# Three-branch sparse attention with gating, output projection, residual and feed-forward

A Trainium2 kernel in raw Bass, and a series of changes to it. Each change is traced through the code, then its result is given.

For each of `B` = 8 batches the kernel normalises and projects 8 tiles of 128 tokens, applies rotary factors, and splits queries, keys and values into bf16 parts so that TensorE products keep high precision. Attention then runs per tile in `NU` = 4 units of 4 heads over own and previous window rows plus compressed and selected columns, and VectorE combines the three branches with gates. While batch b + 1 is projected, batch b passes through the output projection, the residual and the feed-forward step. Every engine has its own instruction stream, and counting semaphores order them; `done(eng, s, n)` waits for `n + 1`. Many views share memory: `parts` and the probability buffers lie in `shared`, and `v_tile` and `v_prev` lie in `rest`.

## The inputs

The reference program's inputs, by name, type and shape:

~~~text
L0_attn_x: float32 [8, 1024, 256]
L0_attn_Wq: float32 [256, 256]
L0_attn_Wk: float32 [256, 256]
L0_attn_Wv: float32 [256, 256]
L0_attn_Wo: float32 [256, 256]
L0_attn_bo: float32 [256]
L0_attn_wk_comp: float32 [16]
L0_attn_wv_comp: float32 [16]
L0_attn_pe: float32 [16, 256]
L0_attn_Wg: float32 [256, 3]
L0_attn_bg: float32 [3]
L0_ffn_CB: float32 [256, 256]
L0_ffn_SCB: float32 [256]
L0_ffn_bias: float32 [256]
~~~

## The kernel

This version passes the check below. Parts that the changes do not touch are left out, as marked.

~~~python
import numpy as np
import concourse.bass as bass
from concourse import mybir
from contextlib import ExitStack
F32 = mybir.dt.float32
BF16 = mybir.dt.bfloat16
F16 = mybir.dt.float16
U32 = mybir.dt.uint32
ALU = mybir.AluOpType
ACT = mybir.ActivationFunctionType
AX = mybir.AxisListType
ds = bass.ds
P = 128
B, S, D = 8, 1024, 256
H, HD = 16, 16
T = S // P
PAIRS = T // 2
DC = D // P
NB = S // 16
NSEL = 16
WIN = 64
NCS = NB + NSEL
KW = P + WIN
U = 4
NU = H // U
VC = HD + 1
V_COLS = (slice(0, VC), slice(VC, VC + HD), slice(VC + HD, VC + 2 * HD))
VPC = VC + 2 * HD
EARLY, LATE = slice(0, H - U), slice(H - U, H)
OC = 3 * VC
NP1 = 3 * D + 3
Q_PARTS = (0, 0, 0, 1, 1, 2)
K_PARTS = (0, 1, 2, 0, 1, 0)
NSLOT = len(Q_PARTS)
KR_ROWS = NSLOT * HD
MASKED = -1e30
LEAST = 1e29
EPS = 1e-5
P_BIAS = 11 * float(np.log(2.0))
# ... lines 40 to 42 left out
    def bits(a):
        return (np.ascontiguousarray(a, np.float32).view(np.uint32) >> 16).astype(np.uint16)
# ... lines 45 to 98 left out
def build(nc, x, Wq, Wk, Wv, Wo, bo, wk_comp, wv_comp, pe_, Wg, bg, CB, SCB, bias, consts, out):
    ctx = ExitStack()
    with ctx:
        def sb(name, shape, dt=F32):
            return ctx.enter_context(nc.sbuf_tensor(name, shape, dt))
        def sem(name):
            return ctx.enter_context(nc.semaphore(name))
# ... lines 106 to 146 left out
        xnT = sb("xnT", [P, 2, DC, P])
        qk = sb("qk", [P, 2, 2 * D])
        rope_s = sb("rope_s", [P, 2, 2 * D])
        roped = sb("roped", [P, 2, 2 * D])
        rest = sb("rest", [P, 2, 4, P])
        shared = sb("shared", [P, 6144])
        parts = shared[:, 0:3 * 4 * P].bitcast(BF16).rearrange("p (a c s) -> p a c s", a=3, c=4)
        taken = [0]
        def part_of_shared(rows, *shape):
            n = int(np.prod(shape))
            a = shared[0:rows, taken[0]:taken[0] + n]
            taken[0] += n
            names = "abc"[:len(shape)]
            return a.rearrange(f"p ({' '.join(names)}) -> p {' '.join(names)}", **dict(zip(names, shape)))
        k_tok = sb("k_tok", [P, T, D])
        attn = k_tok
        q_sums = sb("q_sums", [P, T, 2])
        values = sb("values", [P, T, D])
        v_rest = sb("v_rest", [P, T, D])
        v_parts = sb("v_parts", [P, T, H, VPC], BF16)
        gate = sb("gate", [P, T, 3])
        q_stack = sb("q_stack", [KR_ROWS, H, S], BF16)
# ... lines 169 to 188 left out
        neg_parts = sb("neg_parts", [P, 3, 3, H], BF16)
        block_of = shared[:, 6144 - T * NCS:].rearrange("p (t n) -> p t n", t=T)
        p_own = part_of_shared(P, 2, U * P)
        p_cs = part_of_shared(NCS, 2, U * P)
        p_before = part_of_shared(WIN, 2, U * WIN)
        weighted = part_of_shared(P, 8, 3, HD)
        halves = lambda a: a.bitcast(F16).rearrange("p (s a k) -> p s a k", s=2, a=2)
        own_parts = halves(qk[:].rearrange("p u n -> p (u n)"))
        csp_parts = halves(roped[0:NCS].rearrange("p u n -> p (u n)"))
        before_parts = rope_s[:, 0, 0:U * WIN].bitcast(F16).rearrange("p (s k) -> p s k", s=2)
        rest_b = rest[:].rearrange("p u c q -> p (u c q)").bitcast(BF16)
        v_tile = rest_b[:, 0:H * VPC].rearrange("p (h v) -> p h v", h=H)
        v_prev = rest_b[:, H * VPC:2 * H * VPC].rearrange("p (h v) -> p h v", h=H)
        den = sb("den", [P, H, 3])
        den_inv = sb("den_inv", [P, H, 3])
        weight = sb("weight", [P, H, 3])
        taken[0] = 3072
        x1 = part_of_shared(P, 2, D)
        x1b = part_of_shared(P, 2, D)
# ... lines 208 to 214 left out
        ps = ctx.enter_context(nc.psum_tensor("ps", [P, 8, 512], F32))
        part_dram = nc.dram_tensor("part_dram", [3, 2, H, HD, S], BF16).ap()
        cs_dram = nc.dram_tensor("cs_dram", [3, H, HD, NCS], BF16).ap()
# ... lines 218 to 317 left out
        def shaped(dst, src):
            if len(dst.shape) == 3:
                src = src.rearrange("p (a b) -> p a b", a=dst.shape[1])
            elif len(dst.shape) == 4:
                src = src.rearrange("p (a b c) -> p a b c", a=dst.shape[1], b=dst.shape[2])
            return src
# ... lines 324 to 336 left out
        def done(eng, s, n):
            eng.wait_ge(s, n + 1)
        def settled(eng):
            eng.sem_inc(s_settled, 1)
        class Tile:
            def __init__(self, t, slot, pair, alone, first_two):
                self.t, self.u, self.i = t, slot, pair
                self.alone = alone
                self.first_two = first_two
                self.last = isinstance(t, int) and t == T - 1
        def qk_bank(k):
            return 0 if k.last else 3
        def known(t):
            return Tile(t, t % 2, t // 2, t == 0, t < 2)
        def over_tiles(eng, step):
            step(known(0), known(1), None, None)
            step(known(1), known(2), known(0), None)
            step(known(2), known(3), known(1), known(0))
            with eng.Fori(1, PAIRS - 1) as i:
                c, d, e, f, g = (Tile(i * 2 + k, k % 2, i + k // 2, False, False) for k in range(-1, 4))
                step(e, f, d, c)
                step(f, g, e, d)
            step(known(T - 1), None, known(T - 2), known(T - 3))
        def x_tiles(b):
            return x[ds(b, 1)].rearrange("a (t p) d -> p (a t) d", p=P)
        cs_places = ((slice(0, NB), 0), (slice(NB, NCS), VC))
        block = ctx.enter_context(nc.Block())
        @block.sync
        def _(sp):
# ... lines 366 to 368 left out
            def next_residual(b, i):
                for u in range(2):
                    done(sp, s_x1, b * T + i * 2 + u)
                    settled(sp)
                    sp.wait_ge(s_xr[u], (b * (PAIRS + 1) + i + 1) * 16)
                    settled(sp)
                    t = ((i + 1) % PAIRS) * 2 + u
                    sp.dma_start(x_res[:, u], x[ds(b, 1), t * P:(t + 1) * P].rearrange("a p d -> p (a d)")).then_inc(s_xr[u], 16)
            def store(b, i):
                for u in range(2):
                    t = i * 2 + u
                    done(sp, s_y, b * T + t)
                    settled(sp)
                    sp.dma_start(out[ds(b, 1), t * P:(t + 1) * P].rearrange("a p d -> p (a d)"), y[:, u]).then_inc(s_out[u], 16)
            def parts_out(b, i):
                done(sp, s_lo, b * T + i * 2 + 1)
                settled(sp)
                for part in range(3):
                    sp.dma_start(
                        part_dram[part, :, :, :, i * 2 * P:(i + 1) * 2 * P].rearrange("w (g h) d s -> (h d) (w g) s", g=2),
                        parts[:, part],
                    ).then_inc(s_part_out, 16)
            def stacks_in(b, half):
                sp.wait_ge(s_part_out, (b * PAIRS + half * 2 + 2) * 48)
                settled(sp)
                cols = slice(half * 4 * P, (half + 1) * 4 * P)
                for slot in range(NSLOT):
                    rows = slice(slot * HD, slot * HD + HD)
                    sp.dma_start(q_stack[rows, :, cols], part_dram[Q_PARTS[slot], 0, :, :, cols].rearrange("h d s -> d h s")).then_inc(s_stack, 16)
                    sp.dma_start(k_stack[rows, :, half * 4 * P + WIN:(half + 1) * 4 * P + WIN],
                                 part_dram[K_PARTS[slot], 1, :, :, cols].rearrange("h d s -> d h s")).then_inc(s_stack, 16)
            def side_pass(ob, pb):
                for i in range(PAIRS):
                    if ob is not None:
                        next_residual(ob, i)
                    if pb is not None and i == 2:
                        stacks_in(pb, 0)
                    if ob is not None:
                        store(ob, i)
                    if pb is not None:
                        parts_out(pb, i)
                if pb is not None:
                    stacks_in(pb, 1)
            def side_attention(b, last):
                done(sp, s_ckp, b)
                for g in range(2):
                    sp.dma_start(cs_dram[:, 8 * g:8 * g + 8].rearrange("a h d n -> (h d) a n"),
                                 ck_parts[:, :, g, :]).then_inc(s_cs_out, 16)
                sp.wait_ge(s_cs_out, (b + 1) * 32)
                for slot in range(NSLOT):
                    sp.dma_start(cs_stack[slot * HD:slot * HD + HD], cs_dram[K_PARTS[slot]].rearrange("h d n -> d h n")).then_inc(s_cs_in, 16)
                done(sp, s_vlo, b)
                for hs, loaded in ((EARLY, s_vt[0]), (LATE, s_vt[1])):
                    sp.dma_start(v_tile[:, hs], v_parts[:, 0, hs]).then_inc(loaded, 16)
                    for rows in (slice(0, WIN), slice(WIN, P)):
                        sp.dma_start(v_prev[rows, hs], v_parts[WIN:P, T - 1, hs]).then_inc(loaded, 16)
                if not last:
                    done(sp, s_xused, b)
                    settled(sp)
                    sp.wait_ge(s_x, (b + 1) * 16)
                    settled(sp)
                    sp.dma_start(x_in[:], x_tiles(b + 1)).then_inc(s_x, 16)
                for u in range(2):
                    sp.dma_start(x_res[:, u], x[ds(b, 1), u * P:(u + 1) * P].rearrange("a p d -> p (a d)")).then_inc(s_xr[u], 16)
                with sp.Fori(1, T) as t:
                    for hs, loaded, left in ((EARLY, s_vt[0], 1), (LATE, s_vt[1], 0)):
                        sp.wait_ge(s_pv, (b * T + t) * NU - left)
                        settled(sp)
                        sp.wait_ge(loaded, (b * T + t) * 48)
                        settled(sp)
                        sp.dma_start(v_tile[:, hs], v_parts[:, ds(t, 1), hs].rearrange("p a h d -> p (a h) d")).then_inc(loaded, 16)
                        for rows in (slice(0, WIN), slice(WIN, P)):
                            sp.dma_start(v_prev[rows, hs], v_parts[WIN:P, ds(t - 1, 1), hs].rearrange("p a h d -> p (a h) d")).then_inc(loaded, 16)
            side_pass(None, 0)
            with sp.Fori(0, B - 1) as b:
                side_attention(b, False)
                side_pass(b, b + 1)
                for u in range(2):
                    sp.wait_ge(s_xr[u], (b + 1) * (PAIRS + 1) * 16)
                settled(sp)
            side_attention(B - 1, True)
            side_pass(B - 1, None)
            sp.wait_ge(s_x, B * 16)
            for u in range(2):
                sp.wait_ge(s_out[u], B * PAIRS * 16)
                sp.wait_ge(s_xr[u], B * (PAIRS + 1) * 16)
        @block.tensor
        def _(pe):
# ... lines 457 to 466 left out
            def turned(bank, src, waited_by):
                for c in range(DC):
                    last = pe.transpose(ps[:, bank, c * P:(c + 1) * P], src[:, c * P:(c + 1) * P], ident_f[:])
                last.then_inc(waited_by, 1)
            def turn_xn(b, k):
                n = b * T + k.t
                done(pe, s_xn, n)
                if not k.alone:
                    pe.wait_ge(s_xt, n)
                turned(0, xn[:, k.u], s_xt_ps)
# ... lines 477 to 486 left out
            def turn_qk(b, k):
                n = b * T + k.t
                done(pe, s_rope, n)
                if not k.alone and not k.last:
                    pe.wait_ge(s_rest1, n)
                for c in range(4):
                    last = pe.transpose(ps[:, qk_bank(k), c * P:(c + 1) * P], roped[:, k.u, c * P:(c + 1) * P], ident_f[:])
                last.then_inc(s_qkt, 1)
            def turn_attn(b, k):
                n = b * T + k.t
                done(pe, s_at, n)
                if not k.alone:
                    pe.wait_ge(s_atT, n)
                turned(4, attn_t, s_at_ps)
            def project_out(b, k):
                n = b * T + k.t
                done(pe, s_atT, n)
                if not k.alone:
                    pe.wait_ge(s_x1, n)
                for c in range(DC):
                    last = pe.matmul(ps[:, 5, 0:D], attnT[:, c, :], w_out[:, c, :], start=c == 0, stop=c == DC - 1)
                last.then_inc(s_wo, 1)
            def turn_x2n(b, k):
                n = b * T + k.t
                done(pe, s_x2n, n)
                if not k.alone:
                    pe.wait_ge(s_x2t, n)
                turned(6, x2n, s_x2t_ps)
            def feed_forward(b, k):
                n = b * T + k.t
                done(pe, s_x2t, n)
                if not k.alone:
                    pe.wait_ge(s_ffs, n)
                for c in range(DC):
                    last = pe.matmul(ps[:, 7, 0:D], x2nT[:, c, :], w_ffn[:, c, :], start=c == 0, stop=c == DC - 1)
                last.then_inc(s_ffn, 1)
# ... lines 523 to 546 left out
            def selection(b):
                done(pe, s_ktok, b * T + T - 1)
                done(pe, s_rest1, b * T + T - 1)
                done(pe, s_vg, b * T + T - 1)
                done(pe, s_ck, b)
                done(pe, s_qsum, b)
                for g in range(2):
                    last = pe.matmul(ps[0:1, 1, 0:NB], q_sum[:, g:g + 1], ck[:, g, 0:NB], start=g == 0, stop=g == 1)
                last.then_inc(s_imp_ps, 1)
                done(pe, s_top, b * 4 + 3)
                pe.matmul(ps[:, 2, 0:2], ones[0:1, :], sel_start[0:1, 0:2], start=True, stop=True)
                for j in range(2):
                    last = pe.matmul(ps[:, 2, 2:3], sel_rows[0:1, j, :], sel_start[0:1, j:j + 1], start=j == 0, stop=j == 1)
                last.then_inc(s_start_ps, 1)
                done(pe, s_onehot, b * 2 + 1)
                for g in range(2):
                    for t in range(T):
                        last = pe.matmul(ps[:, 4, g * NSEL:(g + 1) * NSEL], k_tok[:, t, g * P:(g + 1) * P], gather[:, t, NB:NCS], start=t == 0, stop=t == T - 1)
                last.then_inc(s_selk_ps, 1)
                pe.wait_ge(s_stack, (b * 2 + 1) * NSLOT * 2 * 16)
                done(pe, s_start, b)
                first_window_scores(b)
                for t in range(T):
                    pe.matmul(ps[0:NCS, 5, 0:D], gather[:, t, :], values[:, t, :], start=t == 0, stop=False)
                pe.matmul(ps[0:NCS, 5, 0:D], wv_rows, pe_sb, start=False, stop=True).then_inc(s_sel_ps, 1)
# ... lines 572 to 592 left out
            def row_scores(b, t, c):
# ... lines 594 to 606 left out
                pe.matmul(ps[:, 2, 0:U * NCS].rearrange("p (h k) -> p h k", h=U), ident_b[:],
                          cs_mask[:, ds(t, 1), :].broadcast_to([P, U, NCS]), start=False, stop=True, skip_group_check=True).then_inc(s_a, 1)
            def maxima(b, t):
                done(pe, s_neg, (b * T + t) * 5 + 4)
                settled(pe)
                w = ps[0:48, 2, 0:64].bitcast(BF16)
                cs = ps[0:96, 2, 64:128].bitcast(BF16)
                pe.transpose(w, neg_parts[:, 0].rearrange("p a h -> p (a h)"), ident_b[:])
                pe.transpose(cs, neg_parts[:, 1:3].rearrange("p r a h -> p (r a h)"), ident_b[:]).then_inc(s_mt_ps, 1)
            def column_scores(b, t, c, first):
# ... lines 617 to 632 left out
                pe.matmul(ps[0:NCS, 4, :].rearrange("p (h k) -> p h k", h=U), ident_b[:, 0:NCS],
                          cs_mask_cols[:, ds(t * P, P)].unsqueeze(1).broadcast_to([P, U, P]), start=False, stop=True, skip_group_check=True).then_inc(s_b, 1)
                if not first:
                    pe.wait_ge(s_exp, k * 3)
                for hh, h in enumerate(hs):
                    before = ps[0:WIN, 5, hh * WIN:(hh + 1) * WIN]
                    pe.matmul(before, k_stack[:, h, ds(t * P, WIN)], q_stack[:, h, ds(t * P, WIN)], start=hh == 0, stop=False, skip_group_check=True)
                    last = pe.matmul(before, pick_w[:, h, P:KW], rows_w[:, ds(t * P, WIN)], start=False, stop=True, skip_group_check=True)
                last.then_inc(s_b, 1)
            def with_values(b, t, c, first):
                n = b * T + t
                if c == 0:
                    pe.wait_ge(s_vt[0], (n + 1) * 48)
                if c == NU - 1:
                    pe.wait_ge(s_vt[1], (n + 1) * 48)
                if c % 2 == 0 and not first:
                    pe.wait_ge(s_wtd, n * 2 - 1 + c // 2)
                s = c % 2
                heads = [(hh, c * U + hh, ps[:, 6 + c // 2, ((c * U + hh) % 8) * OC:((c * U + hh) % 8 + 1) * OC]) for hh in range(U)]
                products = [(0, 0), (0, 1), (0, 2), (1, 0), (1, 1)]
                done(pe, s_low, (n * NU + c) * 2)
                for hh, h, o in heads:
                    for pp, vp in products:
                        w = VC if vp == 0 else HD
                        pe.matmul(o[:, 0:w], own_parts[:, s, pp, hh * P:(hh + 1) * P], v_tile[:, h, V_COLS[vp]],
                                  start=h % 8 == 0 and (pp, vp) == (0, 0), stop=False, skip_group_check=True)
                done(pe, s_low_cs, n * NU + c)
                if first and c == 0:
                    done(pe, s_cvlo, b * 2 + 1)
                for hh, h, o in heads:
                    for pp, vp in products:
                        pe.matmul(o[:, VC:OC], csp_parts[:, s, pp, hh * P:(hh + 1) * P], cs_parts[:, h, vp, :], start=False, stop=True, skip_group_check=True)
                done(pe, s_low, (n * NU + c) * 2 + 1)
                settled(pe)
                for hh, h, o in heads:
                    for vp, rows in ((0, P), (1, P), (2, WIN)):
                        w = VC if vp == 0 else HD
                        last = pe.matmul(o[0:WIN, 0:w], before_parts[0:rows, s, hh * WIN:(hh + 1) * WIN], v_prev[0:rows, h, V_COLS[vp]],
                                         start=False, stop=True, skip_group_check=True)
                last.then_inc(s_pv, 1)
            def tile(b, t, first, ahead):
                n = b * T + t
                for c in range(NU):
                    if ahead:
                        row_scores(b, t + 1, c)
                    if c == 0:
                        pe.wait_ge(s_mt, 2 * (n + 1))
                    column_scores(b, t, c, first and c == 0)
                    if c:
                        with_values(b, t, c - 1, first)
                    elif not first:
                        with_values(b, t - 1, NU - 1, False)
                if ahead:
                    maxima(b, t + 1)
# ... lines 687 to 708 left out
        def _(act):
            def copy(o, i):
                return act.activation(o, i, ACT.Copy)
            def chunks(a):
                return a.rearrange("p (c q) -> p c q", c=DC)
            def copy_attention(b, k):
                copy(attn_t, attn[:, ds(k.t, 1), :].rearrange("p a d -> p (a d)")).then_inc(s_at, 1)
            def projections_and_output(ob, pb):
                def step(k, after, before, older):
                    if pb is not None:
                        n = pb * T + k.t
                        done(act, s_xt_ps, n)
                        copy(xnT[:, k.u], chunks(ps[:, 0, 0:D])).then_inc(s_xt, 1)
                    if ob is not None:
                        n = ob * T + k.t
                        done(act, s_at_ps, n)
                        if not k.alone:
                            act.wait_ge(s_wo, n)
                        copy(attnT, chunks(ps[:, 4, 0:D])).then_inc(s_atT, 1)
                    if pb is not None:
                        if older:
# ... lines 730 to 732 left out
                        if not k.first_two:
                            act.wait_ge(s_rc, n - 1)
                            act.wait_ge(s_rs, n - 1)
                        copy(qk[:, k.u], ps[:, 1, :]).then_inc(s_qk, 1)
                        copy(values[:, ds(k.t, 1), :].rearrange("p a d -> p (a d)"), ps[:, 2, 0:D])
                        copy(gate[:, ds(k.t, 1), :].rearrange("p a c -> p (a c)"), ps[:, 2, D:D + 3]).then_inc(s_vg, 1)
                    if ob is not None:
                        if before:
# ... lines 741 to 745 left out
                def turn_copied(b, k):
                    n = b * T + k.t
                    done(act, s_x2t_ps, n)
                    if not k.alone:
                        act.wait_ge(s_ffn, n)
                    copy(x2nT, chunks(ps[:, 6, 0:D])).then_inc(s_x2t, 1)
                def high(ob, pb, k):
                    n = pb * T + k.t
                    done(act, s_rope, n)
                    if ob is not None:
                        done(act, s_at, ob * T + k.t)
                    copy(k_tok[:, ds(k.t, 1), :].rearrange("p a d -> p (a d)"), roped[:, k.u, D:2 * D]).then_inc(s_ktok, 1)
                    done(act, s_qkt, n)
                    if not k.first_two:
                        act.wait_ge(s_part_out, (pb * PAIRS + k.i) * 48)
                    here = slice(k.u * P, k.u * P + P)
                    copy(parts[:, 0, :, here], ps[:, qk_bank(k), :].rearrange("p (c q) -> p c q", c=4)).then_inc(s_hi, 1)
                def middle(pb, k):
                    done(act, s_rest, pb * T + k.t)
                    copy(parts[:, 1, :, k.u * P:k.u * P + P], rest[:, k.u]).then_inc(s_mid, 1)
                if ob is not None:
                    done(act, s_attn, (ob * T + T - 1) * 2 + 1)
                    copy_attention(ob, known(0))
                over_tiles(act, step)
                if ob is not None:
                    turn_copied(ob, known(T - 1))
# ... lines 772 to 775 left out
            def probabilities(b, t, c, first):
                k = (b * T + t) * NU + c
                if not first:
                    act.wait_ge(s_pv, k - 1)
                s = c % 2
                for j, (full, halves, scores) in enumerate((
                    (p_own[:, s, :], own_parts[:, s, 0, :], ps[:, 3, :]),
                    (p_cs[:, s, :], csp_parts[:, s, 0, :], ps[0:NCS, 4, :]),
                    (p_before[:, s, :], before_parts[0:WIN, s, :], ps[0:WIN, 5, 0:U * WIN]),
                )):
                    done(act, s_b, k * 3 + j)
                    bias = p_bias[0:full.shape[0], :]
                    act.activation(full, scores, ACT.Exp, bias=bias)
                    act.activation(halves, scores, ACT.Exp, bias=bias).then_inc(s_exp, 1)
            def selection_and_attention(b):
                done(act, s_vg, b * T + T - 1)
                by_head = lambda a: a.rearrange("p t (h d) -> p t h d", h=H)
                copy(v_parts[:, :, :, 0:HD], by_head(values[:])).then_inc(s_vhi, 1)
                done(act, s_vrest, b)
                copy(v_parts[:, :, :, V_COLS[1]], by_head(v_rest[:])).then_inc(s_vmid, 1)
                done(act, s_gsub, b * 3 + 2)
                act.activation(gate[:], gate[:], ACT.Exp).then_inc(s_gexp, 1)
                done(act, s_sel_ps, b)
                for rows, at in cs_places:
                    copy(cs_parts[rows, :, 0, at:at + HD], ps[rows, 5, 0:D].rearrange("p (h d) -> p h d", h=H)).then_inc(s_cvhi, 1)
                for k, (rows, at) in enumerate(cs_places):
                    done(act, s_cvrest, b * 2 + k)
                    copy(cs_parts[rows, :, 1, at:at + HD], cs_rest[rows]).then_inc(s_cvmid, 1)
                for c in range(NU):
                    probabilities(b, 0, c, c < 2)
# ... lines 806 to 815 left out
        def _(dve):
# ... lines 817 to 837 left out
            def statistics(n, which, u, src, bn, mv, ve):
                dve.bn_stats(bn6[:, which, u], src).then_inc(bn, 1)
                done(dve, bn, n)
                settled(dve)
                dve.bn_aggr(mean_var[:, which, u], bn6[:, which, u]).then_inc(mv, 1)
                done(dve, mv, n)
                dve.tensor_scalar(var_eps[:, which, u:u + 1], mean_var[:, which, u, 1:2], EPS, None, ALU.add).then_inc(ve, 1)
            def x_tile(k):
                return x_in[:, ds(k.t, 1), :].rearrange("p a d -> p (a d)")
            def normalise_x(b, k):
                n = b * T + k.t
                done(dve, s_rstd, n)
                if not k.first_two:
                    dve.wait_ge(s_xt_ps, n - 1)
                dve.tensor_scalar(xn[:, k.u], x_tile(k), mean_var[:, 0, k.u, 0:1], rstd[:, 0, k.u:k.u + 1],
                                  ALU.subtract, ALU.mult).then_inc(s_xn, 1)
            def by_16(a):
                return a.rearrange("p (h d) -> p h d", d=HD)
            def rope_cos(b, k):
                n = b * T + k.t
                done(dve, s_qk, n)
                if not k.first_two:
                    dve.wait_ge(s_qkt, n - 1)
                    dve.wait_ge(s_ktok, n - 1)
                dve.tensor_tensor(by_16(roped[:, k.u]), by_16(qk[:, k.u]), cos[:, ds(k.t, 1), :].broadcast_to([P, 2 * H, HD]), ALU.mult).then_inc(s_rc, 1)
            def rope_add(b, k):
                n = b * T + k.t
                done(dve, s_rc, n)
                done(dve, s_rs, n)
                dve.tensor_tensor(roped[:, k.u], roped[:, k.u], rope_s[:, k.u], ALU.add).then_inc(s_rope, 1)
            def split(b, k):
                n = b * T + k.t
                done(dve, s_hi, n)
                here = slice(k.u * P, k.u * P + P)
                if not k.first_two:
                    done(dve, s_lo, n - 2)
                if not k.alone:
                    done(dve, s_ckt, n - 1)
                    settled(dve)
                dve.tensor_tensor(rest[:, k.u], ps[:, qk_bank(k), :].rearrange("p (c q) -> p c q", c=4), parts[:, 0, :, here], ALU.subtract).then_inc(s_rest, 1)
                dve.tensor_tensor(by_16(weighted_k[:]), by_16(ps[:, qk_bank(k), D:2 * D]), wk_all[:].unsqueeze(1).broadcast_to([P, 16, 16]), ALU.mult).then_inc(s_wk, 1)
                dve.tensor_reduce(q_sums[:, ds(k.t, 1), :].rearrange("p a g -> p (a g)"), ps[:, qk_bank(k), 0:D].rearrange("p (g s) -> p g s", g=2), AX.X, ALU.add).then_inc(s_rest1, 1)
                done(dve, s_wk, n)
                dve.tensor_reduce(ck[:, :, ds(k.t * 8, 8)], weighted_k[:].rearrange("p (g n k) -> p g n k", g=2, k=16), AX.X, ALU.add).then_inc(s_ckt, 1)
            def low(b, k):
                n = b * T + k.t
                here = slice(k.u * P, k.u * P + P)
                done(dve, s_mid, n)
                settled(dve)
                dve.tensor_tensor(parts[:, 2, :, here], rest[:, k.u], parts[:, 1, :, here], ALU.subtract).then_inc(s_lo, 1)
            def selection(b):
                done(dve, s_ckt, b * T + T - 1)
                done(dve, s_rest1, b * T + T - 1)
                dve.tensor_tensor(ck[:, :, 0:NB], ck[:, :, 0:NB], pe_key[:].unsqueeze(2).broadcast_to([P, 2, NB]), ALU.add).then_inc(s_ck, 1)
                dve.tensor_reduce(q_sum[:], q_sums[:].rearrange("p t g -> p g t"), AX.X, ALU.add).then_inc(s_qsum, 1)
                low(b, known(T - 2))
                low(b, known(T - 1))
                done(dve, s_imp_ps, b)
                dve.tensor_copy(imp[:], ps[0:1, 1, 0:NB]).then_inc(s_top, 1)
                done(dve, s_top, b * 4)
                settled(dve)
                dve.max(imp_max[:], imp[:]).then_inc(s_top, 1)
                done(dve, s_top, b * 4 + 1)
                settled(dve)
                dve.max_index(imp_idx[:], imp_max[:], imp[:]).then_inc(s_top, 1)
                done(dve, s_top, b * 4 + 2)
                dve.tensor_scalar(sel_start[:], imp_idx[:], 16.0, None, ALU.mult).then_inc(s_top, 1)
                done(dve, s_start_ps, b)
                dve.tensor_copy(start_all[:], ps[:, 2, 0:3]).then_inc(s_start, 1)
                done(dve, s_start, b)
                for j in range(2):
                    cols = slice(NB + 8 * j, NB + 8 * j + 8)
                    dve.tensor_scalar(gather[:, :, cols], since[:], start_all[:, j:j + 1], None, ALU.is_equal).then_inc(s_onehot, 1)
                for j in range(2):
                    cols = slice(NB + 8 * j, NB + 8 * j + 8)
                    dve.tensor_scalar(cs_mask[:, :, cols], since[:], start_all[:, j:j + 1], MASKED, ALU.is_lt, ALU.mult).then_inc(s_smask, 1)
                dve.tensor_scalar(cs_mask_cols[NB:NCS, :], since_cols, start_all[NB:NCS, 2:3], MASKED, ALU.is_lt, ALU.mult).then_inc(s_smask, 1)
                by_head = lambda a: a.rearrange("p t (h d) -> p t h d", h=H)
                done(dve, s_vhi, b)
                dve.tensor_tensor(by_head(v_rest[:]), by_head(values[:]), v_parts[:, :, :, 0:HD], ALU.subtract).then_inc(s_vrest, 1)
                dve.tensor_tensor(gate[:], gate[:], bg_all[:].unsqueeze(1).broadcast_to([P, T, 3]), ALU.add).then_inc(s_gsub, 1)
                done(dve, s_gsub, b * 3)
                dve.tensor_reduce(gate_max[:], gate[:], AX.X, ALU.max).then_inc(s_gsub, 1)
                done(dve, s_gsub, b * 3 + 1)
                dve.tensor_tensor(gate[:], gate[:], gate_max[:].unsqueeze(2).broadcast_to([P, T, 3]), ALU.subtract).then_inc(s_gsub, 1)
                done(dve, s_selk_ps, b)
                dve.tensor_copy(ck[:, :, NB:NCS], ps[:, 4, 0:2 * NSEL].rearrange("p (g n) -> p g n", g=2)).then_inc(s_cks, 1)
                done(dve, s_cks, b * 4)
                dve.tensor_copy(ck_parts[:, 0], ck[:]).then_inc(s_cks, 1)
                done(dve, s_cks, b * 4 + 1)
                dve.tensor_tensor(ck_rest[:], ck[:], ck_parts[:, 0], ALU.subtract).then_inc(s_cks, 1)
                done(dve, s_cks, b * 4 + 2)
                dve.tensor_copy(ck_parts[:, 1], ck_rest[:]).then_inc(s_cks, 1)
                done(dve, s_cks, b * 4 + 3)
                dve.tensor_tensor(ck_parts[:, 2], ck_rest[:], ck_parts[:, 1], ALU.subtract).then_inc(s_ckp, 1)
                done(dve, s_vmid, b)
                dve.tensor_tensor(v_parts[:, :, :, V_COLS[2]], by_head(v_rest[:]), v_parts[:, :, :, V_COLS[1]], ALU.subtract).then_inc(s_vlo, 1)
                reduce_first_windows(b)
            def selected_values(b):
                done(dve, s_sel_ps, b)
                for k, (rows, at) in enumerate(cs_places):
                    done(dve, s_cvhi, b * 2 + k)
                    dve.tensor_tensor(cs_rest[rows], ps[rows, 5, 0:D].rearrange("p (h d) -> p h d", h=H), cs_parts[rows, :, 0, at:at + HD],
                                      ALU.subtract).then_inc(s_cvrest, 1)
                done(dve, s_gexp, b)
                dve.tensor_reduce(gate_sum[:], gate[:], AX.X, ALU.add).then_inc(s_gate, 1)
                done(dve, s_gate, b * 4)
                dve.reciprocal(gate_inv[:], gate_sum[:]).then_inc(s_gate, 1)
                done(dve, s_gate, b * 4 + 1)
                for to, of, n in ((0, 2, 1), (1, 0, 2)):
                    dve.tensor_tensor(branch_gate[:, :, to:to + n], gate[:, :, of:of + n], gate_inv[:].unsqueeze(2).broadcast_to([P, T, n]),
                                      ALU.mult).then_inc(s_gate, 1)
                for k, (rows, at) in enumerate(cs_places):
                    done(dve, s_cvmid, b * 2 + k)
                    dve.tensor_tensor(cs_parts[rows, :, 2, at:at + HD], cs_rest[rows], cs_parts[rows, :, 1, at:at + HD], ALU.subtract).then_inc(s_cvlo, 1)
                done(dve, s_gate, b * 4 + 3)
            def reduce_unit(b, t, c):
# ... lines 955 to 959 left out
                dve.tensor_reduce(neg_max[:, 1, hs], cs[:, :, 0:NB], AX.X, ALU.max, negate=True)
                dve.tensor_reduce(neg_max[:, 2, hs], cs[:, :, NB:NCS], AX.X, ALU.max, negate=True).then_inc(s_max, 1)
            def reduce_first_windows(b):
                for c in range(NU):
                    done(dve, s_fa, b * NU + c)
                    banks = 2 * (c % 2)
                    dve.tensor_reduce(neg_max[:, 0, c * U:c * U + U].rearrange("p (j h) -> p j h", j=2),
                                      ps[:, banks:banks + 2, 0:2 * KW].rearrange("p j (h k) -> p j h k", h=2), AX.X, ALU.max, negate=True).then_inc(s_fmax, 1)
            def reduce_first_cs(b):
                for c in range(NU):
                    done(dve, s_a, b * T * NU + c)
                    cs = ps[:, c, 0:U * NCS].rearrange("p (h k) -> p h k", h=U)
                    dve.tensor_reduce(neg_max[:, 1, c * U:c * U + U], cs[:, :, 0:NB], AX.X, ALU.max, negate=True)
                    dve.tensor_reduce(neg_max[:, 2, c * U:c * U + U], cs[:, :, NB:NCS], AX.X, ALU.max, negate=True).then_inc(s_max, 1)
            def split_maxima(b, t):
# ... lines 975 to 979 left out
                done(dve, s_neg, n * 5 + 1)
                dve.tensor_tensor(neg_rest[:], neg_lim[:], neg_parts[:, :, 0], ALU.subtract).then_inc(s_neg, 1)
                done(dve, s_neg, n * 5 + 2)
                dve.tensor_copy(neg_parts[:, :, 1], neg_rest[:]).then_inc(s_neg, 1)
                done(dve, s_neg, n * 5 + 3)
                dve.tensor_tensor(neg_parts[:, :, 2], neg_rest[:], neg_parts[:, :, 1], ALU.subtract).then_inc(s_neg, 1)
            def copy_maxima(b, t):
                done(dve, s_mt_ps, b * T + t)
                dve.tensor_copy(rows_w[0:48, ds(t * P, P)], ps[0:48, 2, 0:64].bitcast(BF16)).then_inc(s_mt, 1)
                dve.tensor_copy(rows_cs[0:96, ds(t * P, P)], ps[0:96, 2, 64:128].bitcast(BF16)).then_inc(s_mt, 1)
                done(dve, s_mt, (b * T + t) * 2 + 1)
                settled(dve)
            def low_parts(b, t, c):
                k = (b * T + t) * NU + c
                s = c % 2
                done(dve, s_exp, k * 3)
                dve.tensor_tensor(own_parts[:, s, 1, :], p_own[:, s, :], own_parts[:, s, 0, :], ALU.subtract).then_inc(s_low, 1)
                done(dve, s_exp, k * 3 + 2)
                dve.tensor_tensor(before_parts[WIN:P, s, :], p_before[:, s, :], before_parts[0:WIN, s, :], ALU.subtract).then_inc(s_low, 1)
            def combine(b, t, j):
                m = (b * T + t) * 2 + j
                done(dve, s_pv, (b * T + t) * NU + 2 * j + 1)
                hs = slice(8 * j, 8 * j + 8)
                o = ps[:, 6 + j, 0:8 * OC].rearrange("p (h r d) -> p h r d", h=8, r=3)
                dve.tensor_scalar(den[:, hs, :].unsqueeze(3), o[:, :, :, HD:VC], 1e-30, None, ALU.max).then_inc(s_den, 1)
                done(dve, s_den, m * 3)
                dve.reciprocal(den_inv[:, hs], den[:, hs]).then_inc(s_den, 1)
                done(dve, s_den, m * 3 + 1)
                dve.tensor_tensor(weight[:, hs], den_inv[:, hs], branch_gate[:, ds(t, 1), :].broadcast_to([P, 8, 3]), ALU.mult).then_inc(s_den, 1)
                done(dve, s_den, m * 3 + 2)
                dve.tensor_tensor(weighted[:], o[:, :, :, 0:HD], weight[:, hs].unsqueeze(3).broadcast_to([P, 8, 3, HD]),
                                  ALU.mult).then_inc(s_wtd, 1)
                done(dve, s_wtd, m)
                dve.tensor_reduce(attn[:, ds(t, 1), P * j:P * j + P].rearrange("p a (h d) -> p (a h) d", h=8),
                                  weighted[:].rearrange("p h r d -> p h d r"), AX.X, ALU.add).then_inc(s_attn, 1)
                done(dve, s_attn, m)
                settled(dve)
# ... lines 1017 to 1038 left out
            def normalise_x1(b, k):
                n = b * T + k.t
                done(dve, s_rstd2, n)
                if not k.alone:
                    dve.wait_ge(s_x2t_ps, n)
                dve.tensor_scalar(x2n, x1[:, k.u], mean_var[:, 1, k.u, 0:1], rstd[:, 1, k.u:k.u + 1], ALU.subtract, ALU.mult).then_inc(s_x2n, 1)
            def result(b, k):
                n = b * T + k.t
# ... lines 1047 to 1052 left out
                if not k.first_two:
                    dve.wait_ge(s_out[k.u], (b * PAIRS + k.i) * 16)
                dve.tensor_tensor(y[:, k.u], ffn, x1b[:, k.u], ALU.add).then_inc(s_y, 1)
            def projections_and_output(ob, pb):
# ... lines 1057 to 1113 left out
        def _(pool):
            def deviation(n, which, u, ve, out_sem):
                done(pool, ve, n)
                pool.tensor_tensor(rstd[:, which, u:u + 1], var_eps[:, which, u:u + 1], minus_half[:], ALU.pow).then_inc(out_sem, 1)
# ... lines 1118 to 1127 left out
            def projections_and_output(ob, pb):
                def step(k, after, before, older):
                    if pb is not None and after:
                        deviation(pb * T + after.t, 0, after.u, s_ve, s_rstd)
                    if ob is not None:
                        pool.wait_ge(s_xr[k.u], (ob * (PAIRS + 1) + k.i + 1) * 16)
                        pool.tensor_tensor(x_res[:, k.u], x_res[:, k.u], bo_all[:], ALU.add).then_inc(s_xrb, 1)
                    if pb is not None:
# ... lines 1136 to 1145 left out
            def attention(b):
                with pool.Fori(0, T) as t:
                    for c in range(NU):
                        k = (b * T + t) * NU + c
                        done(pool, s_exp, k * 3 + 1)
                        pool.tensor_tensor(csp_parts[:, c % 2, 1, :], p_cs[:, c % 2, :], csp_parts[:, c % 2, 0, :], ALU.subtract).then_inc(s_low_cs, 1)
            pool.wait_ge(s_const, 16 * len(loads))
            pool.wait_ge(s_w, 1)
# ... lines 1154 to 1159 left out
INS = ["L0_attn_x", "L0_attn_Wq", "L0_attn_Wk", "L0_attn_Wv", "L0_attn_Wo", "L0_attn_bo", "L0_attn_wk_comp",
       "L0_attn_wv_comp", "L0_attn_pe", "L0_attn_Wg", "L0_attn_bg", "L0_ffn_CB", "L0_ffn_SCB", "L0_ffn_bias"]
def kernel(**inputs):
# ... lines 1163 to 1168 left out
    for name in INS:
        a = _np.ascontiguousarray(inputs[name])
        arrays[f"in_{name}"] = a
        args.append(nc.dram_tensor(f"in_{name}", a.shape, _mybir.dt.from_np(a.dtype), kind="ExternalInput").ap())
    consts = {}
    for group in shape_constants():
        for name, a in group.items():
            arrays[f"const_{name}"] = a
            consts[name] = nc.dram_tensor(f"const_{name}", a.shape, _mybir.dt.from_np(a.dtype), kind="ExternalInput").ap()
    out = nc.dram_tensor("out", (B, S, D), _mybir.dt.float32, kind="ExternalOutput").ap()
# ... lines 1179 to 1182 left out
~~~

## The check

Each version is built for the chip and then run in the instruction-level simulator with its race detector on. The run must end, and the outputs must be finite and agree with the reference within bounds. A version can fail by a data race (a PSUM bank conflict among them), a semaphore race, a deadlock, NaN or inf, wrong values, a read of memory that it has not written, or a refusal by the build. The simulator fills memory that was never written with NaN and refuses most reads of bytes that still belong to an earlier tile.

## Change 1, to the kernel above

~~~diff
--- before.py
+++ after.py
@@ -150,7 +150,7 @@
         roped = sb("roped", [P, 2, 2 * D])
         rest = sb("rest", [P, 2, 4, P])
         shared = sb("shared", [P, 6144])
-        parts = shared[:, 0:3 * 4 * P].bitcast(BF16).rearrange("p (a c s) -> p a c s", a=3, c=4)
+        parts = shared[:, 0:3 * 4 * 2 * P].bitcast(BF16).rearrange("p (a c s) -> p a c s", a=3, c=4)
         taken = [0]
         def part_of_shared(rows, *shape):
             n = int(np.prod(shape))
@@ -346,6 +346,8 @@
                 self.last = isinstance(t, int) and t == T - 1
         def qk_bank(k):
             return 0 if k.last else 3
+        def here(k):
+            return ds((k.i % 2) * 2 * P + k.u * P, P)
         def known(t):
             return Tile(t, t % 2, t // 2, t == 0, t < 2)
         def over_tiles(eng, step):
@@ -386,10 +388,10 @@
                 for part in range(3):
                     sp.dma_start(
                         part_dram[part, :, :, :, i * 2 * P:(i + 1) * 2 * P].rearrange("w (g h) d s -> (h d) (w g) s", g=2),
-                        parts[:, part],
+                        parts[:, part, :, (i % 2) * 2 * P:(i % 2 + 1) * 2 * P],
                     ).then_inc(s_part_out, 16)
             def stacks_in(b, half):
-                sp.wait_ge(s_part_out, (b * PAIRS + half * 2 + 2) * 48)
+                sp.wait_ge(s_part_out, (b * PAIRS + half * 2 + 2) * 48 + 1)
                 settled(sp)
                 cols = slice(half * 4 * P, (half + 1) * 4 * P)
                 for slot in range(NSLOT):
@@ -439,6 +441,7 @@
                         sp.dma_start(v_tile[:, hs], v_parts[:, ds(t, 1), hs].rearrange("p a h d -> p (a h) d")).then_inc(loaded, 16)
                         for rows in (slice(0, WIN), slice(WIN, P)):
                             sp.dma_start(v_prev[rows, hs], v_parts[WIN:P, ds(t - 1, 1), hs].rearrange("p a h d -> p (a h) d")).then_inc(loaded, 16)
+            sp.sem_inc(s_part_out, 1)
             side_pass(None, 0)
             with sp.Fori(0, B - 1) as b:
                 side_attention(b, False)
@@ -757,12 +760,11 @@
                     copy(k_tok[:, ds(k.t, 1), :].rearrange("p a d -> p (a d)"), roped[:, k.u, D:2 * D]).then_inc(s_ktok, 1)
                     done(act, s_qkt, n)
                     if not k.first_two:
-                        act.wait_ge(s_part_out, (pb * PAIRS + k.i) * 48)
-                    here = slice(k.u * P, k.u * P + P)
-                    copy(parts[:, 0, :, here], ps[:, qk_bank(k), :].rearrange("p (c q) -> p c q", c=4)).then_inc(s_hi, 1)
+                        act.wait_ge(s_part_out, (pb * PAIRS + k.i - 1) * 48 + 1)
+                    copy(parts[:, 0, :, here(k)], ps[:, qk_bank(k), :].rearrange("p (c q) -> p c q", c=4)).then_inc(s_hi, 1)
                 def middle(pb, k):
                     done(act, s_rest, pb * T + k.t)
-                    copy(parts[:, 1, :, k.u * P:k.u * P + P], rest[:, k.u]).then_inc(s_mid, 1)
+                    copy(parts[:, 1, :, here(k)], rest[:, k.u]).then_inc(s_mid, 1)
                 if ob is not None:
                     done(act, s_attn, (ob * T + T - 1) * 2 + 1)
                     copy_attention(ob, known(0))
@@ -868,23 +870,21 @@
             def split(b, k):
                 n = b * T + k.t
                 done(dve, s_hi, n)
-                here = slice(k.u * P, k.u * P + P)
                 if not k.first_two:
                     done(dve, s_lo, n - 2)
                 if not k.alone:
                     done(dve, s_ckt, n - 1)
                     settled(dve)
-                dve.tensor_tensor(rest[:, k.u], ps[:, qk_bank(k), :].rearrange("p (c q) -> p c q", c=4), parts[:, 0, :, here], ALU.subtract).then_inc(s_rest, 1)
+                dve.tensor_tensor(rest[:, k.u], ps[:, qk_bank(k), :].rearrange("p (c q) -> p c q", c=4), parts[:, 0, :, here(k)], ALU.subtract).then_inc(s_rest, 1)
                 dve.tensor_tensor(by_16(weighted_k[:]), by_16(ps[:, qk_bank(k), D:2 * D]), wk_all[:].unsqueeze(1).broadcast_to([P, 16, 16]), ALU.mult).then_inc(s_wk, 1)
                 dve.tensor_reduce(q_sums[:, ds(k.t, 1), :].rearrange("p a g -> p (a g)"), ps[:, qk_bank(k), 0:D].rearrange("p (g s) -> p g s", g=2), AX.X, ALU.add).then_inc(s_rest1, 1)
                 done(dve, s_wk, n)
                 dve.tensor_reduce(ck[:, :, ds(k.t * 8, 8)], weighted_k[:].rearrange("p (g n k) -> p g n k", g=2, k=16), AX.X, ALU.add).then_inc(s_ckt, 1)
             def low(b, k):
                 n = b * T + k.t
-                here = slice(k.u * P, k.u * P + P)
                 done(dve, s_mid, n)
                 settled(dve)
-                dve.tensor_tensor(parts[:, 2, :, here], rest[:, k.u], parts[:, 1, :, here], ALU.subtract).then_inc(s_lo, 1)
+                dve.tensor_tensor(parts[:, 2, :, here(k)], rest[:, k.u], parts[:, 1, :, here(k)], ALU.subtract).then_inc(s_lo, 1)
             def selection(b):
                 done(dve, s_ckt, b * T + T - 1)
                 done(dve, s_rest1, b * T + T - 1)
~~~

The change doubles `parts` to two pair-sized halves chosen by `here(k)`, lets `high` run one pair further ahead of `parts_out`, and offsets `s_part_out` by one. Two things are to be checked: whether the wider `parts` overlaps no live buffer in `shared`, and whether the value of `s_part_out` awaited in `high` can be reached only when the half's earlier stores have all completed.

`parts` now covers words 0 to 3071 of `shared`. `x1` starts at word 3072 and `block_of` at 6144 − 8·80 = 5504. `p_own` to `weighted` fill words 0 to 2943, but they serve attention, and ACT passes `done(act, s_attn, (ob * T + T - 1) * 2 + 1)` before the pass that fills `parts`. The first place holds.

`here(k)` gives pairs 0 and 2 the same half. In batch 0, `high` for pair 2 waits for (2 − 1)·48 + 1 = 49, meant as the initial 1 plus pair 0's three stores. Pair 1's `high` waits only for 1, so `done(sp, s_lo, 3)` can be met while pair 0's stores are in flight. `parts_out(0, 1)` then adds three stores on the same semaphore.

By the DMA page of the Trainium skill, a store's 16 engines finish independently, each adding 1. Eight engines finishing all six stores give 48 while eight others still read pair 0's half. Either pair's increments can satisfy the wait, which is a semaphore race, and ACT may overwrite unread bytes.

Verdict: it fails with a semaphore race.

Result: the version failed with a semaphore race.

~~~text
SemaphoreRace: SP (I-104) increments semaphore 127:parts_in_dram from 49 to 65 and is not ordered after Activation (I-8353)'s wait for it >= 49, which can be met by SP (I-99) (incremented it to 17), SP (I-100) (incremented it to 33), SP (I-101) (incremented it to 49) and also by SP (I-100) (incremented it to 33), SP (I-101) (incremented it to 49) and this update: on hardware the wait may pass after either.
~~~

## Change 2, to the kernel above

~~~diff
--- before.py
+++ after.py
@@ -195,10 +195,10 @@
         halves = lambda a: a.bitcast(F16).rearrange("p (s a k) -> p s a k", s=2, a=2)
         own_parts = halves(qk[:].rearrange("p u n -> p (u n)"))
         csp_parts = halves(roped[0:NCS].rearrange("p u n -> p (u n)"))
-        before_parts = rope_s[:, 0, 0:U * WIN].bitcast(F16).rearrange("p (s k) -> p s k", s=2)
+        before_parts = halves(rope_s[0:WIN, 0])
         rest_b = rest[:].rearrange("p u c q -> p (u c q)").bitcast(BF16)
         v_tile = rest_b[:, 0:H * VPC].rearrange("p (h v) -> p h v", h=H)
-        v_prev = rest_b[:, H * VPC:2 * H * VPC].rearrange("p (h v) -> p h v", h=H)
+        v_prev = rest_b[0:WIN, H * VPC:2 * H * VPC].rearrange("p (h v) -> p h v", h=H)
         den = sb("den", [P, H, 3])
         den_inv = sb("den_inv", [P, H, 3])
         weight = sb("weight", [P, H, 3])
@@ -420,8 +420,7 @@
                 done(sp, s_vlo, b)
                 for hs, loaded in ((EARLY, s_vt[0]), (LATE, s_vt[1])):
                     sp.dma_start(v_tile[:, hs], v_parts[:, 0, hs]).then_inc(loaded, 16)
-                    for rows in (slice(0, WIN), slice(WIN, P)):
-                        sp.dma_start(v_prev[rows, hs], v_parts[WIN:P, T - 1, hs]).then_inc(loaded, 16)
+                    sp.dma_start(v_prev[:, hs], v_parts[WIN:P, T - 1, hs]).then_inc(loaded, 16)
                 if not last:
                     done(sp, s_xused, b)
                     settled(sp)
@@ -434,11 +433,10 @@
                     for hs, loaded, left in ((EARLY, s_vt[0], 1), (LATE, s_vt[1], 0)):
                         sp.wait_ge(s_pv, (b * T + t) * NU - left)
                         settled(sp)
-                        sp.wait_ge(loaded, (b * T + t) * 48)
+                        sp.wait_ge(loaded, (b * T + t) * 32)
                         settled(sp)
                         sp.dma_start(v_tile[:, hs], v_parts[:, ds(t, 1), hs].rearrange("p a h d -> p (a h) d")).then_inc(loaded, 16)
-                        for rows in (slice(0, WIN), slice(WIN, P)):
-                            sp.dma_start(v_prev[rows, hs], v_parts[WIN:P, ds(t - 1, 1), hs].rearrange("p a h d -> p (a h) d")).then_inc(loaded, 16)
+                        sp.dma_start(v_prev[:, hs], v_parts[WIN:P, ds(t - 1, 1), hs].rearrange("p a h d -> p (a h) d")).then_inc(loaded, 16)
             side_pass(None, 0)
             with sp.Fori(0, B - 1) as b:
                 side_attention(b, False)
@@ -665,9 +663,9 @@
                 done(pe, s_low, (n * NU + c) * 2 + 1)
                 settled(pe)
                 for hh, h, o in heads:
-                    for vp, rows in ((0, P), (1, P), (2, WIN)):
+                    for pp, vp in products:
                         w = VC if vp == 0 else HD
-                        last = pe.matmul(o[0:WIN, 0:w], before_parts[0:rows, s, hh * WIN:(hh + 1) * WIN], v_prev[0:rows, h, V_COLS[vp]],
+                        last = pe.matmul(o[0:WIN, 0:w], before_parts[:, s, pp, hh * WIN:(hh + 1) * WIN], v_prev[:, h, V_COLS[vp]],
                                          start=False, stop=True, skip_group_check=True)
                 last.then_inc(s_pv, 1)
             def tile(b, t, first, ahead):
@@ -781,7 +779,7 @@
                 for j, (full, halves, scores) in enumerate((
                     (p_own[:, s, :], own_parts[:, s, 0, :], ps[:, 3, :]),
                     (p_cs[:, s, :], csp_parts[:, s, 0, :], ps[0:NCS, 4, :]),
-                    (p_before[:, s, :], before_parts[0:WIN, s, :], ps[0:WIN, 5, 0:U * WIN]),
+                    (p_before[:, s, :], before_parts[:, s, 0, :], ps[0:WIN, 5, 0:U * WIN]),
                 )):
                     done(act, s_b, k * 3 + j)
                     bias = p_bias[0:full.shape[0], :]
@@ -920,6 +918,8 @@
                 dve.tensor_reduce(gate_max[:], gate[:], AX.X, ALU.max).then_inc(s_gsub, 1)
                 done(dve, s_gsub, b * 3 + 1)
                 dve.tensor_tensor(gate[:], gate[:], gate_max[:].unsqueeze(2).broadcast_to([P, T, 3]), ALU.subtract).then_inc(s_gsub, 1)
+                done(dve, s_vmid, b)
+                dve.tensor_tensor(v_parts[:, :, :, V_COLS[2]], by_head(v_rest[:]), v_parts[:, :, :, V_COLS[1]], ALU.subtract).then_inc(s_vlo, 1)
                 done(dve, s_selk_ps, b)
                 dve.tensor_copy(ck[:, :, NB:NCS], ps[:, 4, 0:2 * NSEL].rearrange("p (g n) -> p g n", g=2)).then_inc(s_cks, 1)
                 done(dve, s_cks, b * 4)
@@ -930,8 +930,6 @@
                 dve.tensor_copy(ck_parts[:, 1], ck_rest[:]).then_inc(s_cks, 1)
                 done(dve, s_cks, b * 4 + 3)
                 dve.tensor_tensor(ck_parts[:, 2], ck_rest[:], ck_parts[:, 1], ALU.subtract).then_inc(s_ckp, 1)
-                done(dve, s_vmid, b)
-                dve.tensor_tensor(v_parts[:, :, :, V_COLS[2]], by_head(v_rest[:]), v_parts[:, :, :, V_COLS[1]], ALU.subtract).then_inc(s_vlo, 1)
                 reduce_first_windows(b)
             def selected_values(b):
                 done(dve, s_sel_ps, b)
@@ -995,7 +993,7 @@
                 done(dve, s_exp, k * 3)
                 dve.tensor_tensor(own_parts[:, s, 1, :], p_own[:, s, :], own_parts[:, s, 0, :], ALU.subtract).then_inc(s_low, 1)
                 done(dve, s_exp, k * 3 + 2)
-                dve.tensor_tensor(before_parts[WIN:P, s, :], p_before[:, s, :], before_parts[0:WIN, s, :], ALU.subtract).then_inc(s_low, 1)
+                dve.tensor_tensor(before_parts[:, s, 1, :], p_before[:, s, :], before_parts[:, s, 0, :], ALU.subtract).then_inc(s_low, 1)
             def combine(b, t, j):
                 m = (b * T + t) * 2 + j
                 done(dve, s_pv, (b * T + t) * NU + 2 * j + 1)
~~~

The change keeps `before_parts` and `v_prev` on `WIN` rows, loads `v_prev` with one DMA, uses five `products` for it, and moves the `s_vlo` step earlier. Two things are to be checked: whether the five products through the new `before_parts` view sum the same terms as before, and whether the `s_vt` waits in `side_attention` and `with_values` match the increments their loads make.

`halves(rope_s[0:WIN, 0])` turns 512 words into 1024 F16 values: 2 slots, 2 halves, 256 columns, and 256 is `U * WIN`. The old matmuls contracted high rows 0 to 63 and low rows 64 to 127 together against value parts 0 and 1, and the high rows alone against part 2. `products` lists (0,0), (0,1), (0,2), (1,0), (1,1), the same five terms, so the first place holds.

Each head group now gets two loads of 16 per tile. The wait in `side_attention` was set to 32 per tile, but `with_values` still has `pe.wait_ge(s_vt[0], (n + 1) * 48)`. For batch 0, tile 0, SP issues the two `EARLY` loads and `s_vt[0]` stops at 32, while PE waits for 48 at `c == 0`.

The next increment of `s_vt[0]` stands in SP's loop at t = 1, behind a wait for `s_pv` of 1·4 − 1 = 3. `s_pv` rises only at `last.then_inc(s_pv, 1)`, the end of `with_values`; PE has finished no unit, so it is 0. PE waits for SP and SP waits for PE: a deadlock.

Verdict: it deadlocks.

Result: the version deadlocked.

~~~text
DeadlockException: Deadlock detected!
simulate(): machine quiescent with 9 timeline(s) still parked — deadlock:
  Core 0: PE waits for SP, SP waits for PE.
  The program has branches, so an instruction said to be still to come may never run.
  Core 0: PE is stuck at I-8214 (FusedRegOps, just before kernel.py:655): tile_values_in (Sem133) is 32 and must be >= 48. SP I-164 (DMACopy, kernel.py:422) adds 16 on each pass of its loop, and SP is stuck in that loop at I-203; 7 more instructions would add to it.
  Core 0: SP is stuck at I-203 (EventSemaphore): probabilities_used (Sem167) is 0 and must be >= 3. PE I-1024 (Matmult, kernel.py:668) would add 1, but comes 63 instructions after I-8214, where PE is stuck; 23 more instructions would add to it.
[cut]
~~~

## Change 3, to the kernel above

~~~diff
--- before.py
+++ after.py
@@ -195,10 +195,10 @@
         halves = lambda a: a.bitcast(F16).rearrange("p (s a k) -> p s a k", s=2, a=2)
         own_parts = halves(qk[:].rearrange("p u n -> p (u n)"))
         csp_parts = halves(roped[0:NCS].rearrange("p u n -> p (u n)"))
-        before_parts = rope_s[:, 0, 0:U * WIN].bitcast(F16).rearrange("p (s k) -> p s k", s=2)
+        before_parts = halves(rope_s[0:WIN, 0])
         rest_b = rest[:].rearrange("p u c q -> p (u c q)").bitcast(BF16)
         v_tile = rest_b[:, 0:H * VPC].rearrange("p (h v) -> p h v", h=H)
-        v_prev = rest_b[:, H * VPC:2 * H * VPC].rearrange("p (h v) -> p h v", h=H)
+        v_prev = rest_b[0:WIN, H * VPC:2 * H * VPC].rearrange("p (h v) -> p h v", h=H)
         den = sb("den", [P, H, 3])
         den_inv = sb("den_inv", [P, H, 3])
         weight = sb("weight", [P, H, 3])
@@ -420,8 +420,7 @@
                 done(sp, s_vlo, b)
                 for hs, loaded in ((EARLY, s_vt[0]), (LATE, s_vt[1])):
                     sp.dma_start(v_tile[:, hs], v_parts[:, 0, hs]).then_inc(loaded, 16)
-                    for rows in (slice(0, WIN), slice(WIN, P)):
-                        sp.dma_start(v_prev[rows, hs], v_parts[WIN:P, T - 1, hs]).then_inc(loaded, 16)
+                    sp.dma_start(v_prev[:, hs], v_parts[WIN:P, T - 1, hs]).then_inc(loaded, 16)
                 if not last:
                     done(sp, s_xused, b)
                     settled(sp)
@@ -434,11 +433,10 @@
                     for hs, loaded, left in ((EARLY, s_vt[0], 1), (LATE, s_vt[1], 0)):
                         sp.wait_ge(s_pv, (b * T + t) * NU - left)
                         settled(sp)
-                        sp.wait_ge(loaded, (b * T + t) * 48)
+                        sp.wait_ge(loaded, (b * T + t) * 32)
                         settled(sp)
                         sp.dma_start(v_tile[:, hs], v_parts[:, ds(t, 1), hs].rearrange("p a h d -> p (a h) d")).then_inc(loaded, 16)
-                        for rows in (slice(0, WIN), slice(WIN, P)):
-                            sp.dma_start(v_prev[rows, hs], v_parts[WIN:P, ds(t - 1, 1), hs].rearrange("p a h d -> p (a h) d")).then_inc(loaded, 16)
+                        sp.dma_start(v_prev[:, hs], v_parts[WIN:P, ds(t - 1, 1), hs].rearrange("p a h d -> p (a h) d")).then_inc(loaded, 16)
             side_pass(None, 0)
             with sp.Fori(0, B - 1) as b:
                 side_attention(b, False)
@@ -642,9 +640,9 @@
             def with_values(b, t, c, first):
                 n = b * T + t
                 if c == 0:
-                    pe.wait_ge(s_vt[0], (n + 1) * 48)
+                    pe.wait_ge(s_vt[0], (n + 1) * 32)
                 if c == NU - 1:
-                    pe.wait_ge(s_vt[1], (n + 1) * 48)
+                    pe.wait_ge(s_vt[1], (n + 1) * 32)
                 if c % 2 == 0 and not first:
                     pe.wait_ge(s_wtd, n * 2 - 1 + c // 2)
                 s = c % 2
@@ -665,9 +663,9 @@
                 done(pe, s_low, (n * NU + c) * 2 + 1)
                 settled(pe)
                 for hh, h, o in heads:
-                    for vp, rows in ((0, P), (1, P), (2, WIN)):
+                    for pp, vp in products:
                         w = VC if vp == 0 else HD
-                        last = pe.matmul(o[0:WIN, 0:w], before_parts[0:rows, s, hh * WIN:(hh + 1) * WIN], v_prev[0:rows, h, V_COLS[vp]],
+                        last = pe.matmul(o[0:WIN, 0:w], before_parts[:, s, pp, hh * WIN:(hh + 1) * WIN], v_prev[:, h, V_COLS[vp]],
                                          start=False, stop=True, skip_group_check=True)
                 last.then_inc(s_pv, 1)
             def tile(b, t, first, ahead):
@@ -781,7 +779,7 @@
                 for j, (full, halves, scores) in enumerate((
                     (p_own[:, s, :], own_parts[:, s, 0, :], ps[:, 3, :]),
                     (p_cs[:, s, :], csp_parts[:, s, 0, :], ps[0:NCS, 4, :]),
-                    (p_before[:, s, :], before_parts[0:WIN, s, :], ps[0:WIN, 5, 0:U * WIN]),
+                    (p_before[:, s, :], before_parts[:, s, 0, :], ps[0:WIN, 5, 0:U * WIN]),
                 )):
                     done(act, s_b, k * 3 + j)
                     bias = p_bias[0:full.shape[0], :]
@@ -920,6 +918,8 @@
                 dve.tensor_reduce(gate_max[:], gate[:], AX.X, ALU.max).then_inc(s_gsub, 1)
                 done(dve, s_gsub, b * 3 + 1)
                 dve.tensor_tensor(gate[:], gate[:], gate_max[:].unsqueeze(2).broadcast_to([P, T, 3]), ALU.subtract).then_inc(s_gsub, 1)
+                done(dve, s_vmid, b)
+                dve.tensor_tensor(v_parts[:, :, :, V_COLS[2]], by_head(v_rest[:]), v_parts[:, :, :, V_COLS[1]], ALU.subtract).then_inc(s_vlo, 1)
                 done(dve, s_selk_ps, b)
                 dve.tensor_copy(ck[:, :, NB:NCS], ps[:, 4, 0:2 * NSEL].rearrange("p (g n) -> p g n", g=2)).then_inc(s_cks, 1)
                 done(dve, s_cks, b * 4)
@@ -930,8 +930,6 @@
                 dve.tensor_copy(ck_parts[:, 1], ck_rest[:]).then_inc(s_cks, 1)
                 done(dve, s_cks, b * 4 + 3)
                 dve.tensor_tensor(ck_parts[:, 2], ck_rest[:], ck_parts[:, 1], ALU.subtract).then_inc(s_ckp, 1)
-                done(dve, s_vmid, b)
-                dve.tensor_tensor(v_parts[:, :, :, V_COLS[2]], by_head(v_rest[:]), v_parts[:, :, :, V_COLS[1]], ALU.subtract).then_inc(s_vlo, 1)
                 reduce_first_windows(b)
             def selected_values(b):
                 done(dve, s_sel_ps, b)
@@ -995,7 +993,7 @@
                 done(dve, s_exp, k * 3)
                 dve.tensor_tensor(own_parts[:, s, 1, :], p_own[:, s, :], own_parts[:, s, 0, :], ALU.subtract).then_inc(s_low, 1)
                 done(dve, s_exp, k * 3 + 2)
-                dve.tensor_tensor(before_parts[WIN:P, s, :], p_before[:, s, :], before_parts[0:WIN, s, :], ALU.subtract).then_inc(s_low, 1)
+                dve.tensor_tensor(before_parts[:, s, 1, :], p_before[:, s, :], before_parts[:, s, 0, :], ALU.subtract).then_inc(s_low, 1)
             def combine(b, t, j):
                 m = (b * T + t) * 2 + j
                 done(dve, s_pv, (b * T + t) * NU + 2 * j + 1)
~~~

The change keeps `before_parts` and `v_prev` on `WIN` rows, loads `v_prev` with one DMA, sets the `s_vt` counts to 32 per tile, and moves the `s_vlo` step earlier. Two things are to be checked: whether every `s_vt` wait equals the increments of the loads it covers, and whether each `before_parts` half is written before the five products in `with_values` read it.

Per tile each of `s_vt[0]` and `s_vt[1]` now receives two loads of 16, for `v_tile` and `v_prev`. Before issuing tile t, SP waits for `(b * T + t) * 32`, all earlier loads; PE waits for `(n + 1) * 32`, exactly tile n's. `EARLY` loads of tile n + 1 need `s_pv` at 4(n + 1) − 1, so PE has already passed `c == 0` of tile n; `LATE` loads need 4(n + 1). Within a batch, no later load can fill an earlier count or overwrite a buffer in use. The next batch's first loads follow its `parts_out`, whose `s_lo` needs copies that ACT makes after all of this batch's `s_attn`, and so after all of its `s_pv`.

ACT writes half 0 of unit k and brings `s_exp` to 3k + 3. DVE awaits that, writes half 1, and raises `s_low` to 2k + 2, which PE awaits before the five products. Within a batch, slot `c % 2` is reused only after `act.wait_ge(s_pv, k - 1)`, when unit k − 2 has finished.

The moved subtraction still raises `s_vlo` once per batch, after `done(dve, s_vmid, b)`. ACT's `s_vmid` needs `s_vrest`, which stands above it, and nothing behind `s_selk_ps`, so no wait is circular.

Verdict: it passes the check.

Result: the version passed the check.

## Change 4, on top of change 3

~~~diff
--- before.py
+++ after.py
@@ -930,6 +930,8 @@
                 dve.tensor_copy(ck_parts[:, 1], ck_rest[:]).then_inc(s_cks, 1)
                 done(dve, s_cks, b * 4 + 3)
                 dve.tensor_tensor(ck_parts[:, 2], ck_rest[:], ck_parts[:, 1], ALU.subtract).then_inc(s_ckp, 1)
+                done(dve, s_vmid, b)
+                dve.tensor_tensor(v_parts[:, :, :, V_COLS[2]], by_head(v_rest[:]), v_parts[:, :, :, V_COLS[1]], ALU.subtract).then_inc(s_vlo, 1)
                 reduce_first_windows(b)
             def selected_values(b):
                 done(dve, s_sel_ps, b)
~~~

The change adds, after the `s_ckp` step in the vector engine's `selection`, another write of the low value parts into `v_parts` with an increment of `s_vlo`, beside the earlier one. Two things are to be checked: whether no load of `v_parts` by `side_attention` can overlap a write of it, and whether the `s_vlo` count that `done(sp, s_vlo, b)` awaits belongs to batch `b`.

SP loads `v_tile` from `v_parts[:, 0, hs]` after two gates, `done(sp, s_ckp, b)` and `done(sp, s_vlo, b)`. On the DVE the order is the early subtraction with its `s_vlo`, the four `s_cks` steps, the `s_ckp` step, and then the added subtraction. In batch 0 the early subtraction makes `s_vlo` 1 and the next-to-last of these steps makes `s_ckp` 1, so both gates open before the added subtraction has finished. The `s_cs_out` wait between them counts only SP's stores of `ck_parts`.

The added instruction writes columns 33 to 48 of all 16 heads in all 8 tiles. The `EARLY` load reads all 49 columns of heads 0 to 11 of tile 0, so the two overlap with nothing between them.

In the version it starts from, `s_vlo` rose by 1 per batch. Now it rises by 2: at batch 1 the awaited 2 is already there from batch 0, so the count belongs to the batch no longer. The repeated subtraction stores equal bits, but the check refuses this data race.

Verdict: it fails with a data race.

Result: the version failed with a data race.

~~~text
RaceCondition: Single-core race (core 0)
READ(v_parts) without proper synchronization with prior op WRITE(v_parts) which is DVE instruction #127, but this READ is only synchronized with DVE instructions through #126. The current op is SDMA packets on HWDGE queue of SP (qSPDynamicHW) engines 0,1,2,3,4,5,6,7,8,9,10,11,12,13,14,15 (#88 on engine 0).
Prior Instruction I-6226 : DVE TensorTensor wait:S[values_mid]>=R[DVE_tmp_6170] out=[dt.bfloat16@v_parts_set+33:[[6272, 128], [49, 128], [1, 16]]] in=[dt.float32@v_rest_set:[[2048, 128], [1, 2048]], dt.bfloat16@v_parts_set+17:[[6272, 128], [49, 128], [1, 16]]] op=AluOpType.subtract  update:S[values_low]++1
[cut]
~~~

## Change 5, to the kernel above

~~~diff
--- before.py
+++ after.py
@@ -642,9 +642,9 @@
             def with_values(b, t, c, first):
                 n = b * T + t
                 if c == 0:
-                    pe.wait_ge(s_vt[0], (n + 1) * 48)
+                    pe.wait_ge(s_vt[0], (n + 1) * 32)
                 if c == NU - 1:
-                    pe.wait_ge(s_vt[1], (n + 1) * 48)
+                    pe.wait_ge(s_vt[1], (n + 1) * 32)
                 if c % 2 == 0 and not first:
                     pe.wait_ge(s_wtd, n * 2 - 1 + c // 2)
                 s = c % 2
~~~

The change lowers the two `s_vt` waits in `with_values` from 48 to 32 per tile and leaves the loads and waits in `side_attention` as they are. Two things are to be checked: whether `s_vt` at `(n + 1) * 32` means that every load of `v_tile` and `v_prev` for tile `n` has landed, and whether the `s_pv` wait in `side_attention` still keeps later loads behind the matmuls reading those buffers.

`side_attention` issues three loads of 16 per tile on each `s_vt` semaphore: `v_tile`, then `v_prev` for rows 0 to 63 and for rows 64 to 127. Tile 0 therefore completes at 48, and PE now waits for (0 + 1)·32 = 32. The three loads are in flight together. The DMA page of the Trainium skill splits loads of 128 or 64 partitions over 16 engines that finish independently, each adding 1 per load. Eleven engines finishing all three loads give 33 while five have delivered nothing.

So 32 may come from the first two loads, from the last two, or from a mixture, which is a semaphore race at the first `with_values`. PE may read `v_tile` or `v_prev` before it is filled. By tile 2 the awaited 96 equals the 2·48 of tiles 0 and 1, so that wait covers none of its own loads; the fault at tile 0 comes first.

At the second place, `EARLY` loads of tile t, from t = 1 on, still need `s_pv` at `(b * T + t) * NU - 1` and `LATE` loads need one more. Finished matmuls raise `s_pv`, so that order stands, but it protects only against overwriting.

Verdict: it fails with a semaphore race.

Result: the version failed with a semaphore race.

~~~text
SemaphoreRace: PE (I-8030) waits for semaphore $133 tile_values_in >= 32, which can be met by SP (I-164) (incremented it to 16), SP (I-165) (incremented it to 32) and also by SP (I-165) (incremented it to 32), SP (I-166) (incremented it to 48): on hardware the wait may pass after either.
~~~
